# A change to a kernel

A Trainium2 kernel in Tile for eight cores. Each change is traced through the code before it is run; then its result is given, and at the end why.

## The inputs

From the reference program:

~~~python
kernel_name = 'mk_adj_preln_d4_adj_r2_cc2d4e'
~~~

The reference program's inputs, by name, type and shape, before any split over the cores:

~~~text
x: bfloat16 [8, 1024, 128]
adj: bfloat16 [8, 1024, 1024]
L0_gnn_eps: bfloat16 [1]
L0_gnn_W1: bfloat16 [128, 256]
L0_gnn_b1: bfloat16 [256]
L0_gnn_W2: bfloat16 [256, 128]
L0_gnn_b2: bfloat16 [128]
L1_gnn_W: bfloat16 [128, 128]
L1_gnn_b: bfloat16 [128]
L2_gnn_W_q: bfloat16 [128, 128]
L2_gnn_W_k: bfloat16 [128, 128]
L2_gnn_W_v: bfloat16 [128, 128]
L2_gnn_W_e: bfloat16 [8, 1]
L2_gnn_W_o: bfloat16 [128, 128]
L3_gnn_W: bfloat16 [4, 128, 128]
L3_gnn_w1: bfloat16 [4, 128]
L3_gnn_b1: bfloat16 [4]
L3_gnn_w2: bfloat16 [4, 128]
L3_gnn_b2: bfloat16 [4]
L3_gnn_alpha: bfloat16 [4]
L3_gnn_bias: bfloat16 [4, 128]
~~~

## The kernel

This version passes the check below. Parts that the changes do not touch are left out, as marked.

~~~python
import concourse.bass as bass
import concourse.tile as tile
from concourse import mybir
from concourse.masks import make_identity
from concourse.kernels.custom_comms.mesh import tile_mesh_allgather_device
F32 = mybir.dt.float32
BF = mybir.dt.bfloat16
ALU = mybir.AluOpType
ACT = mybir.ActivationFunctionType
AX = mybir.AxisListType
P = 128
NT = 8
N = 1024
D = 128
HW = 512
YA = 514
def input_shard_spec():
    core = ("core_a", "core_b", "hbm")
    return {"x": (core, None, None), "adj": (core, None, None)}
def kernel(tc, ins, outs):
    nc = tc.nc
    out = outs[0]
    from contextlib import ExitStack
    with ExitStack() as st:
        cp = st.enter_context(tc.tile_pool(name="const", bufs=1))
        wk = st.enter_context(tc.tile_pool(name="work", bufs=2))
        sm = st.enter_context(tc.tile_pool(name="small", bufs=4))
        ps = st.enter_context(tc.tile_pool(name="psum", bufs=1, space=bass.MemoryType.PSUM))
        ET_ = mybir.EngineType
        body(ExitStack, gather, tc, nc, ins, out, cp, wk, sm, ps, lambda: tc.manual_schedule(engines={ET_.PE, ET_.Activation, ET_.DVE}))
def body(ExitStack, send, tc, nc, ins, out, cp, wk, sm, ps, manual):
    V, S, G, T = nc.vector, nc.scalar, nc.gpsimd, nc.tensor
    PP = {}
    def psum_phase(name):
        if PP:
            PP["cm"].__exit__(None, None, None)
        PP["cm"] = tc.tile_pool(name=name, bufs=1, space=bass.MemoryType.PSUM)
        PP["p"] = PP["cm"].__enter__()
    psum_phase("psE")
    def big(dt=F32, shape=None):
        return PP["p"].tile(shape or [P, 1024], dt, name="S", tag="S", bufs=3)
    def small(dt=F32, shape=None, tag=None):
        return ps.tile(shape or [P, 512], dt, name="A", tag="A", bufs=2)
    idb = cp.tile([P, P], BF, name="idb")
    make_identity(nc, idb[:])
    ones = cp.tile([P, P], BF, name="ones")
    G.memset(ones[:], 1.0)
    epsc = cp.tile([P, 1], F32, name="epsc")
    V.memset(epsc[:], 1e-5)
    wrm = cp.tile([P, HW], BF, name="wrm")
    V.memset(wrm[:], 0.001)
    S.preload_act_table_set("natural_log_exp_and_others")
    xb = cp.tile([P, NT, D], BF, name="xb", tag="xb")
    xin = ins["x"][0].rearrange("(a p b) d -> p a b d", a=2, p=P, b=4)
    adj = ins["adj"][0].rearrange("(a p b) m -> a b p m", a=2, p=P, b=4)
    adjN = cp.tile([P, NT, N], BF, name="adjN", tag="adjN")
    W1 = cp.tile([P, 256], BF, name="W1")
    W2 = cp.tile([P, 2, D], BF, name="W2")
    L1W = cp.tile([P, D], BF, name="L1W")
    Wqkvo = cp.tile([P, 4, D], BF, name="Wqkvo")
    W3 = cp.tile([P, 4, D], BF, name="W3")
    sv = cp.tile([P, 23], BF, name="sv")
    b2 = cp.tile([P, D], BF, name="b2")
    l1b = cp.tile([P, D], BF, name="l1b")
    biasb = cp.tile([P, 512], BF, name="biasb")
    w12 = cp.tile([P, 2, 4], BF, name="w12")
    def ld(o, i):
        nc.sync.dma_start(out=o, in_=i)
    def lda(t):
        ld(adjN[:, t, :], adj[t // 4, t % 4])
# ... lines 71 to 90 left out
    b12 = cp.tile([P, 8], BF, name="b12")
# ... lines 92 to 98 left out
    xs = cp.tile([P, NT, D], F32, name="xs")
    def ln_bn1(src, t0, nt):
        bss = []
        for t in range(t0, t0 + nt):
            bs = sm.tile([P, 6], F32, name="bs", bufs=9)
            V.bn_stats(out=bs[:], in_=src[:, t, :])
            bss.append(bs)
        return bss
    def ln_ag(bss):
        mv = sm.tile([P, NT, 2], F32, name="mv")
        for k in range(len(bss)):
            V.bn_aggr(out=mv[:, k, :], in_=bss[k][:])
        return mv
    def ln_bn(src, t0, nt):
        return ln_ag(ln_bn1(src, t0, nt))
    def ln_rs(mv, nt):
        lnv = sm.tile([P, NT], F32, name="lnv")
        S.activation(lnv[:, :nt], mv[:, :nt, 1], ACT.Ln, bias=epsc[:])
        rs = sm.tile([P, NT], F32, name="rs")
        S.activation(rs[:, :nt], lnv[:, :nt], ACT.Exp, scale=-0.5)
        return rs
    def ln_nm(mv, rs, t0, nt, extra=None):
        if extra is not None:
            V.tensor_tensor(rs[:, :nt], rs[:, :nt], extra[:, t0:t0 + nt], op=ALU.mult)
        nm = sm.tile([P, NT], F32, name="nm")
        V.scalar_tensor_tensor(nm[:, :nt], mv[:, :nt, 0], -1.0, rs[:, :nt], op0=ALU.mult, op1=ALU.mult)
        return nm
    def ln_apply(dst, src, t0, nt, rs, nm, nact=2):
        ys = []
        for k in range(nt):
            t = t0 + k
            if k < nact:
                S.activation(dst[:, t, 0:D], src[:, t, :], ACT.Relu, bias=nm[:, k:k + 1], scale=rs[:, k:k + 1])
            else:
                y = sm.tile([P, D], F32, name="lny")
                V.tensor_scalar(y[:], src[:, t, :], rs[:, k:k + 1], nm[:, k:k + 1], op0=ALU.mult, op1=ALU.add)
                ys.append((t, y))
        for t, y in ys:
            V.tensor_scalar(dst[:, t, 0:D], y[:], 0.0, None, op0=ALU.max)
    h0 = cp.tile([P, NT, D], BF, name="h0", tag="hA")
    adjT = cp.tile([P, NT, N], BF, name="adjT")
    svf = cp.tile([P, 23], F32, name="svf")
    eps1, we, al = svf[:, 0:1], svf[:, 3:11], svf[:, 11:15]
    b1 = svf[:, 1:3]
    epsI = cp.tile([P, P], BF, name="epsI")
    weI = cp.tile([P, 8, P], BF, name="weI")
    wT = cp.tile([P, 5, D], BF, name="wT")
    o1 = cp.tile([P, 2, N], BF, name="o1", tag="zp")
    h1 = cp.tile([P, NT, D], BF, name="h1")
    h0T = cp.tile([P, N], BF, name="h0T", tag="h0T")
    deg = cp.tile([P, NT], F32, name="deg")
    dpos = cp.tile([P, NT], F32, name="dpos")
    dinv = cp.tile([P, NT], F32, name="dinv")
    amax = cp.tile([P, NT], BF, name="amax")
    G.tensor_copy(out=svf[:, 0:3], in_=sv[:, 0:3])
    G.tensor_tensor(xs[:], xb[:], b2[:].unsqueeze(1).to_broadcast([P, NT, D]), op=ALU.add)
    def colblk(a, t, b):
        return a[:, t, :].rearrange("p (a q b) -> p a b q", a=2, q=P, b=4)[:, b // 4, b % 4, :]
    def Tst(t):
        pt = small(BF, [P, NT, P])
        for b in range(NT):
            T.transpose(pt[:, b, :], colblk(adjN, t, b), idb[:])
        return pt
    def Tev(t, pt):
        if t % 2 == 0:
            S.copy(out=adjT[:, :, t * P:(t + 1) * P], in_=pt[:])
        else:
            V.tensor_copy(out=adjT[:, :, t * P:(t + 1) * P], in_=pt[:])
    pag = big()
    pdb = big(F32, [P, 2, 512])
    pcc = big(F32, [P, NT, D])
    def Ast(c):
        c0 = c * 256
        pa = pag[:, c0:c0 + 256]
        for m in range(NT):
            T.matmul(pa, lhsT=h0[:, m, :], rhs=adjT[:, m, c0:c0 + 256], start=(m == 0), stop=(m == NT - 1))
            if m < 2:
                T.matmul(pag[:, c0 + m * P:c0 + (m + 1) * P], lhsT=h0[:, 2 * c + m, :], rhs=epsI[:], start=False, stop=False, skip_group_check=True)
    def Aev(c):
        c0 = c * 256
        S.copy(out=h0T[:, c0:c0 + 256], in_=pag[:, c0:c0 + 256])
    def Dmm(c):
        for t in (2 * c, 2 * c + 1):
            for m in range(NT):
                T.matmul(pdb[:, 0, t:t + 1], lhsT=adjT[:, m, t * P:(t + 1) * P], rhs=ones[:, 0:1], start=(m == 0), stop=(m == NT - 1))
    def Dst():
        V.tensor_scalar(deg[:], pdb[:, 0, 0:NT], 1.0, None, op0=ALU.add)
        V.tensor_scalar(dpos[:], deg[:], 0.0, None, op0=ALU.is_gt)
        V.tensor_scalar(dinv[:], deg[:], 1e-18, None, op0=ALU.max)
        S.activation(dinv[:], dinv[:], ACT.Ln)
        S.activation(dinv[:], dinv[:], ACT.Exp, scale=-0.5)
    def Dfin():
        V.tensor_tensor(dinv[:], dinv[:], dpos[:], op=ALU.mult)
    def Bst(c):
        c0 = c * 256
        pa = pdb[:, 1, :].rearrange("p (k n) -> p k n", k=2)
        for k in range(2):
            T.matmul(pa[:, k, :], lhsT=W1[:, k * P:(k + 1) * P], rhs=h0T[:, c0:c0 + 256], start=True, stop=True)
        S.activation(o1[:, 0, c0:c0 + 256], pa[:, 0, :], ACT.Relu, bias=b1[:, 0:1])
        V.tensor_scalar(o1[:, 1, c0:c0 + 256], pa[:, 1, :], b1[:, 1:2], 0.0, op0=ALU.add, op1=ALU.max)
    def Cst(c):
        cs = slice(2 * c, 2 * c + 2)
        for t in (2 * c, 2 * c + 1):
            for k in range(2):
                T.matmul(pcc[:, t, :], lhsT=o1[:, k, t * P:(t + 1) * P], rhs=W2[:, k, :], start=(k == 0), stop=(k == 1))
        V.tensor_tensor(xs[:, cs, :], xs[:, cs, :], pcc[:, cs, :], op=ALU.add)
    m4 = cp.tile([P, NT, 64], BF, name="m4")
    mx = {}
    def MxA(t):
        mx[t] = wk.tile([P, 2, 512], BF, name="m1", tag="l1tmp", bufs=1)
        V.tensor_tensor(mx[t][:], adjN[:, t:t + 2, 0:512], adjN[:, t:t + 2, 512:1024], op=ALU.max)
    def MxB(t):
        m2 = wk.tile([P, 2, 256], BF, name="m2", bufs=1)
        V.tensor_tensor(m2[:], mx[t][:, :, 0:256], mx[t][:, :, 256:512], op=ALU.max)
        mx[t] = m2
    def MxC(t):
        m3 = wk.tile([P, 2, 128], BF, name="m3", bufs=1)
        V.tensor_tensor(m3[:], mx[t][:, :, 0:128], mx[t][:, :, 128:256], op=ALU.max)
        mx[t] = m3
    def MxD(t):
        V.tensor_tensor(m4[:, t:t + 2, :], mx[t][:, :, 0:64], mx[t][:, :, 64:128], op=ALU.max)
    qkw = cp.tile([P, 2, 2, 4, 32], BF, name="qkw")
    G.memset(qkw[:], 0.0)
    wTr = wT[:].rearrange("p w (g h d) -> p w g h d", g=2, h=4)
    a1T = cp.tile([P, N], BF, name="a1T", tag="aggT")
    h2 = cp.tile([P, NT, D], BF, name="h2", tag="hA")
    h2T = cp.tile([P, N], BF, name="h2T")
    qk = cp.tile([P, 2, 2, N], BF, name="qk", tag="qk")
    vx = cp.tile([P, NT, 8, 17], BF, name="vx")
    maskT = cp.tile([P, NT, N], BF, name="maskT")
    def mask(j):
        V.tensor_scalar(maskT[:, j, :], adjT[:, j, :], 0.0, None, op0=ALU.not_equal)
    def warm(n, ps_):
        for _ in range(n):
            T.matmul(ps_, lhsT=wrm[:, 0:P], rhs=wrm[:], start=True, stop=True)
    def early():
        warm(8, pdb[:, 1, :])
        p0 = Tst(0)
        p1 = Tst(1)
        m0 = ln_bn(xb, 0, 4)
        s0 = ln_rs(m0, 4)
        m1 = ln_bn(xb, 4, 4)
        n0 = ln_nm(m0, s0, 0, 4)
        ln_apply(h0, xb, 0, 4, s0, n0)
        s1 = ln_rs(m1, 4)
        warm(2, pdb[:, 1, :])
        Tev(0, p0)
        n1 = ln_nm(m1, s1, 4, 4)
        Tev(1, p1)
        ln_apply(h0, xb, 4, 4, s1, n1)
        p2 = Tst(2)
        p3 = Tst(3)
        V.scalar_tensor_tensor(epsI[:], idb[:], eps1, idb[:], op0=ALU.mult, op1=ALU.add)
        Tev(2, p2)
        Tev(3, p3)
        Ast(0)
        p4 = Tst(4)
        Aev(0)
        p5 = Tst(5)
        Tev(4, p4)
        Tev(5, p5)
        Bst(0)
        Ast(1)
        p6 = Tst(6)
        Aev(1)
        Cst(0)
        p7 = Tst(7)
        Tev(6, p6)
        Tev(7, p7)
        Bst(1)
        bA = ln_bn1(xs, 0, 2)
        Ast(2)
        Aev(2)
        Cst(1)
        Dmm(0)
        Bst(2)
        bA += ln_bn1(xs, 2, 2)
        Ast(3)
        Aev(3)
        Dmm(1)
        Cst(2)
        Bst(3)
        Dmm(2)
        Dmm(3)
        bB = ln_bn1(xs, 4, 2)
        Dst()
        mA = ln_ag(bA)
        sA = ln_rs(mA, 4)
# ... lines 287 to 298 left out
        S.copy(out=wT[:], in_=pw[:, 0:5, :])
        pa1 = big()
        def agg1(m):
            for nh in range(2):
                T.matmul(pa1[:, nh * HW:(nh + 1) * HW], lhsT=h1[:, m, :], rhs=adjT[:, m, nh * HW:(nh + 1) * HW], start=(m == 0), stop=(m == NT - 1))
            if m < 7:
                T.matmul(pa1[:, m * P:(m + 1) * P], lhsT=h1[:, m, :], rhs=idb[:], start=False, stop=False, skip_group_check=True)
            if m == 6:
                T.matmul(pa1[:, 7 * P:8 * P], lhsT=h1[:, 7, :], rhs=idb[:], start=False, stop=False, skip_group_check=True)
# ... lines 308 to 318 left out
        S.copy(out=a1T[:, HW:N], in_=pa1[:, HW:N])
        pl1 = big(F32, [P, NT, D])
        def W1st(hf):
            for t in range(hf * 4, hf * 4 + 4):
                T.matmul(pl1[:, t, :], lhsT=a1T[:, t * P:(t + 1) * P], rhs=wT[:, 4, :], start=True, stop=True)
        def l1t(hf, a, b, tmp=None):
            t0 = hf * 4
            if tmp is None:
                tmp = wk.tile([P, 4, D], F32, name="l1tmp", bufs=1)
            for t in range(t0 + a, t0 + b):
                V.scalar_tensor_tensor(tmp[:, t - t0, :], pl1[:, t, :], dinv[:, t:t + 1], l1b[:], op0=ALU.mult, op1=ALU.add)
            return tmp
        def l1x(hf, tmp):
            hs = slice(hf * 4, hf * 4 + 4)
            V.scalar_tensor_tensor(xs[:, hs, :], tmp[:], 0.0, xs[:, hs, :], op0=ALU.max, op1=ALU.add)
# ... lines 334 to 356 left out
    def transpose_rows(dst, src, t0, nt, act=False):
        pt = small(BF, [P, NT, P])
        for t in range(t0, t0 + nt):
            T.transpose(pt[:, t - t0, :], src[:, t, 0:D], idb[:])
        (S.copy if act else V.tensor_copy)(out=dst[:, t0 * P:(t0 + nt) * P], in_=pt[:, :nt, :].rearrange("p a b -> p (a b)"))
    def qkst(hf, g, ws_=(0, 1)):
        sl = slice(hf * HW, (hf + 1) * HW)
        for w in ws_:
            pa = small()
            T.matmul(pa[:], lhsT=qkw[:, w, g].rearrange("p h d -> p (h d)"), rhs=h2T[:, sl], start=True, stop=True)
            if w == 0:
                V.tensor_copy(out=qk[:, g, 0, sl], in_=pa[:])
            else:
                S.copy(out=qk[:, g, 1, sl], in_=pa[:])
    def vst(hf):
        pa = small(F32, [P, 4, 8, 16])
        for q in range(4):
            t = hf * 4 + q
            T.matmul(pa[:, q].rearrange("p h d -> p (h d)"), lhsT=h2T[:, t * P:(t + 1) * P], rhs=wT[:, 2, :], start=True, stop=True)
        V.tensor_copy(out=vx[:, hf * 4:hf * 4 + 4, :, 0:16], in_=pa[:])
    amd = cp.tile([P, NT, P], BF, name="amd", tag="zm")
    amB = cp.tile([P, N], BF, name="amB", tag="h0T")
    dfT = cp.tile([P, NT, N], BF, name="dfT", tag="adjN")
    MT = cp.tile([P, NT, N], BF, name="MT")
    ET = cp.tile([P, NT, N], BF, name="ET")
    W3T = cp.tile([P, 4, D], BF, name="W3T")
    ww1 = cp.tile([P, 4, P], BF, name="ww1")
    ww2 = cp.tile([P, 8], BF, name="ww2")
    rcA = cp.tile([P, 4, 16], F32, name="rcA")
    okf = cp.tile([P, 2, 4, 8], BF, name="okf")
    okr = cp.tile([P, 2, 4, 16], BF, name="okr")
    flag = cp.tile([P, 1], mybir.dt.int32, name="flag")
    fsq = cp.tile([P, 2, 4, 8], F32, name="fsq")
    w3s = cp.tile([P, 4, D], BF, name="w3s")
    w3a = cp.tile([P, 4, D], BF, name="w3a")
    oma = cp.tile([P, 4], F32, name="oma")
    i4 = cp.tile([P, 4, P], BF, name="i4")
    G.tensor_copy(out=i4[:], in_=idb[:].unsqueeze(1).to_broadcast([P, 4, P]))
    row0 = cp.tile([P, P], BF, name="row0")
    G.memset(row0[:], 0.0)
    G.memset(row0[0:1, :], 1.0)
    qI = cp.tile([P, P], BF, name="qI")
    h3 = cp.tile([P, NT, D + 1], BF, name="h3")
    G.memset(h3[:, :, D:D + 1], 1.0)
    h3T = cp.tile([P, N], BF, name="h3T")
    fts = cp.tile([P, NT, 4, D + 1], BF, name="fts")
    rB = cp.tile([P, 4, N], BF, name="rB")
    tj = cp.tile([P, NT, 4], F32, name="tj")
    vj = cp.tile([P, NT, 4], F32, name="vj")
    def w3prep1():
        pw = small(BF, [P, NT, P])
        for h in range(4):
            T.transpose(pw[:, h, :], W3[:, h, :], idb[:])
        V.tensor_copy(out=W3T[:], in_=pw[:, 0:4, :])
    def w3prep2():
        pf = small(F32, [P, 2, 4])
        for w in range(2):
            for h in range(4):
                T.matmul(pf[:, 1 - w, h:h + 1], lhsT=W3T[:, h, :], rhs=w12[:, w, h:h + 1], start=True, stop=True)
        V.tensor_copy(out=ww2[:].rearrange("p (w h) -> p w h", w=2), in_=pf[:])
        G.tensor_copy(out=ww1[:], in_=ww2[:, 4:8].unsqueeze(2).to_broadcast([P, 4, P]))
    def w3prep3():
        G.tensor_scalar(oma[:], al, -1.0, 1.0, op0=ALU.mult, op1=ALU.add)
        for h in range(4):
            G.tensor_scalar(w3s[:, h, :], W3[:, h, :], oma[:, h:h + 1], None, op0=ALU.mult)
    def w3prep4():
        for h in range(4):
            G.tensor_scalar(w3a[:, h, :], W3[:, h, :], al[:, h:h + 1], None, op0=ALU.mult)
        G.tensor_scalar(qI[:], idb[:], 0.25, None, op0=ALU.mult)
    def amx1():
        G.tensor_copy(out=amd[:], in_=amax[:].unsqueeze(2).to_broadcast([P, NT, P]))
    def amx2(hf):
        pm = small()
        for t in range(4):
            T.matmul(pm[:, t * P:(t + 1) * P], lhsT=amd[:, hf * 4 + t, :], rhs=idb[:], start=True, stop=True)
        V.tensor_copy(out=amB[:, hf * HW:(hf + 1) * HW], in_=pm[:])
    def dft(j):
        G.tensor_tensor(dfT[:, j, :], adjT[:, j, :], amB[:], op=ALU.subtract)
    def mtq(j):
        S.activation(MT[:, j, 0:HW], dfT[:, j, 0:HW], ACT.Exp, scale=1e9)
    fill, post = {}, {}
    def at(step, f):
        fill.setdefault(step, []).append(f)
# ... lines 440 to 463 left out
    def epilogue(ih, att):
# ... lines 465 to 472 left out
        aT = wk.tile([P, 4, P], BF, name="aT", bufs=1)
        V.tensor_copy(out=aT[:], in_=pt[:, 0:4, :])
        yield
        po = small(F32, [P, 4, D])
        for q in range(4):
            T.matmul(po[:, q, :], lhsT=aT[:, q, :], rhs=wT[:, 3, :], start=True, stop=True)
        yield
        V.tensor_tensor(xs[:, ts, :], xs[:, ts, :], po[:], op=ALU.add)
        yield
        mv = ln_bn(xs, t0, 4)
        yield
        yield
        rs = ln_rs(mv, 4)
        yield
        nm = ln_nm(mv, rs, t0, 4)
        if last:
            ln_apply(h3, xs, t0, 4, rs, nm, 2)
        else:
            ln_apply(h3, xs, t0, 2, rs, nm, 0)
            yield
            yield
            ln_apply(h3, xs, t0 + 2, 2, rs[:, 2:4], nm[:, 2:4], 0)
            yield
            yield
        G.tensor_scalar(xs[:, ts, :], xs[:, ts, :], -1.0, None, op0=ALU.add)
        yield
        pt = small(BF, [P, NT, P])
        for q in range(4):
            T.transpose(pt[:, q, :], h3[:, t0 + q, 0:D], idb[:])
        yield
        V.tensor_copy(out=h3T[:, cs], in_=pt[:, 0:4, :].rearrange("p a b -> p (a b)"))
        yield
        pf2 = small(F32, [P, 4, 8])
        for q in range(4):
            T.matmul(pf2[:, q, :], lhsT=h3T[:, (t0 + q) * P:(t0 + q + 1) * P], rhs=ww2[:], start=True, stop=False)
            T.matmul(pf2[:, q, :], lhsT=ones[:], rhs=b12[:], start=False, stop=True)
        if last:
            prb = [big(F32, [P, 2, 512]) for _ in range(2)]
            for h in range(4):
                T.matmul(prb[h // 2][:, h % 2, :], lhsT=ww1[:, h, :], rhs=h3T[:, cs], start=True, stop=True)
        yield
        S.activation(vj[:, ts, :], pf2[:, :, 0:4], ACT.Exp, scale=0.2)
        S.activation(tj[:, ts, :], pf2[:, :, 0:4], ACT.Exp, scale=0.8)
        V.tensor_copy(out=fsq[:, ih], in_=pf2[:])
        V.tensor_copy(out=fts[:, ts, :, D:D + 1], in_=vj[:, ts, :].unsqueeze(3))
        yield
        if last:
            pfb = [big(F32, [P, 2, 512])]
        for h in range(4):
            if not last:
                pp = small(F32, [P, 512])
                T.matmul(pp[:], lhsT=ww1[:, h, :], rhs=h3T[:, cs], start=True, stop=True)
                yield
                S.activation(rB[:, h, cs], pp[:], ACT.Exp, scale=0.8)
                yield
        for q in range(4):
            t = t0 + q
            if last:
                if q == 2:
                    yield
                    S.activation(rB[:, 0:2, cs], prb[0][:], ACT.Exp, scale=0.8)
                    S.activation(rB[:, 2:4, cs], prb[1][:], ACT.Exp, scale=0.8)
                    yield
                    pfb.append(big(F32, [P, 2, 512]))
                pp = pfb[q // 2][:, q % 2, :]
            else:
                pt_ = small(F32, [P, 512])
                pp = pt_[:]
            T.matmul(pp, lhsT=h3T[:, t * P:(t + 1) * P], rhs=w3a[:].rearrange("p h d -> p (h d)"), start=True, stop=True)
            if not last:
                yield
                V.tensor_tensor(fts[:, t, :, 0:D], pp.rearrange("p (h d) -> p h d", h=4), vj[:, t, :].unsqueeze(2).to_broadcast([P, 4, D]), op=ALU.mult)
                yield
        if last:
            yield
            for q in range(4):
                V.tensor_tensor(fts[:, t0 + q, :, 0:D], pfb[q // 2][:, q % 2, :].rearrange("p (h d) -> p h d", h=4), vj[:, t0 + q, :].unsqueeze(2).to_broadcast([P, 4, D]), op=ALU.mult)
            yield
    def unit_u(ih, h, jp):
        isl = slice(ih * HW, (ih + 1) * HW)
        u = wk.tile([P, 2, 512], BF, name="u", tag="e", bufs=4)
        for k in range(2):
            V.tensor_scalar(u[:, k, :], rB[:, h, isl], tj[:, jp * 2 + k, h:h + 1], 1.0, op0=ALU.mult, op1=ALU.max)
        return u
    def unit_w(ih, jp, u, name, tag, bufs, pool=False):
        isl = slice(ih * HW, (ih + 1) * HW)
        w = wk.tile([P, 2, 512], BF, name=name, tag=tag, bufs=bufs)
        (G if pool else V).tensor_tensor(w[:], u[:], MT[:, jp * 2:jp * 2 + 2, isl], op=ALU.mult)
        return w
    pre = {}
    def prework(h, jp, pool=False):
        pre[h, jp] = unit_w(0, jp, unit_u(0, h, jp), "wa", "wa", 8, pool)
    mst = ExitStack()
    if True:
        mst.enter_context(manual())
        early()
        xsave = nc.dram_tensor("xsave", [P, NT * D], F32)
        nc.sync.dma_start(out=xsave[:, :], in_=xs[:].rearrange("p t d -> p (t d)"))
        pends = []
        epi = None
        cur = {}
        def flush_av():
            ih, g, j, ws = pends.pop(0)
            if j == 0:
                cur["pA"] = small(F32, [P, 4, 4, 17])
                if g == 0:
                    cur["att"] = wk.tile([P, 4, D], BF, name="att", bufs=1)
            pA, att = cur["pA"], cur["att"]
            for hh in range(4):
                for it in range(4):
                    T.matmul(pA[:, it, hh, :], lhsT=ws[hh // 2][:, hh % 2, it * P:(it + 1) * P], rhs=vx[:, j, g * 4 + hh, :], start=(j == 0 and hh == 0 and it == 0), stop=(j == NT - 1), skip_group_check=True)
            return (ih, g, pA, att) if j == NT - 1 else None
        def normalise(ih, g, pA, att):
            rc = rcA[:, ih * 2 + g, :].rearrange("p (a h o) -> p a h o", a=4, o=1)
            V.reciprocal(rc, pA[:, :, :, 16:17])
            V.tensor_tensor(att[:, :, g * 64:(g + 1) * 64].rearrange("p a (h d) -> p a h d", h=4), pA[:, :, :, 0:16], rc.to_broadcast([P, 4, 4, 16]), op=ALU.mult)
        step = 0
        psum_phase("psM")
        s6 = [PP["p"].tile([P, 512], F32, name="s%d" % k) for k in range(6)]
        def bank(n):
            return s6[n % 6][:]
        for ih in range(2):
            isl = slice(ih * HW, (ih + 1) * HW)
            for g in range(2):
                for j in range(NT):
                    prs = [bank(4 * step + hh) for hh in range(4)]
                    for hh in range(4):
                        T.matmul(prs[hh], lhsT=weI[:, g * 4 + hh, :], rhs=adjT[:, j, isl], start=True, stop=False)
                    for hh in range(4):
                        r = 32 * hh
                        T.matmul(prs[hh], lhsT=qk[r:r + 32, g, 1, j * P:(j + 1) * P], rhs=qk[r:r + 32, g, 0, isl], start=False, stop=True, tile_position=(r, 0))
                    done = flush_av() if len(pends) == 2 else None
                    if epi is not None:
                        next(epi, None)
                    ws = []
                    for pr in range(2):
                        e = wk.tile([P, 2, 512], BF, name="e", tag="e", bufs=4)
                        for k in range(2):
                            S.activation(e[:, k, :], prs[pr * 2 + k], ACT.Exp)
                        if pr == 0:
                            if epi is not None and next(epi, 1) == 1:
                                epi = None
                            if done:
                                normalise(*done)
                                if done[1] == 1:
                                    epi = epilogue(done[0], done[3])
                            for f in fill.get(step, []):
                                f()
                        w = wk.tile([P, 2, 512], BF, name="w", tag="w", bufs=6)
                        V.tensor_tensor(w[:], e[:], maskT[:, j, isl].unsqueeze(1).to_broadcast([P, 2, 512]), op=ALU.mult)
                        ws.append(w)
                    pends.append((ih, g, j, ws))
                    for f in post.get(step, []):
                        f()
                    step += 1
        flush_av()
        for _ in epi or ():
            pass
        normalise(*flush_av())
        epi = epilogue(1, cur["att"])
        def mt(j):
            sl_ = slice(0, N) if j >= 4 else slice(HW, N)
            S.activation(MT[:, j, sl_], dfT[:, j, sl_], ACT.Exp, scale=1e9)
        psum_phase("psF")
        todo = [(h, jp) for h in range(4) for jp in range(2)][5:]
        next(epi)
        for j in range(6):
            mt(j)
        next(epi)
        next(epi)
        wps = big(F32, [P, 2, 512])
        warm(8, wps[:, 0, :])
        u0 = unit_u(0, *todo[0])
        next(epi)
        next(epi)
        next(epi)
        next(epi)
        pre[todo[0]] = unit_w(0, todo[0][1], u0, "wa", "wa", 8)
        next(epi)
        next(epi)
        u1 = unit_u(0, *todo[1])
        next(epi)
        next(epi)
        pre[todo[1]] = unit_w(0, todo[1][1], u1, "wa", "wa", 8)
        next(epi)
        u2 = unit_u(0, *todo[2])
        pre[todo[2]] = unit_w(0, todo[2][1], u2, "wa", "wa", 8)
        next(epi)
        next(epi)
        mt(6)
        mt(7)
        for _ in epi:
            pass
        base = cp.tile([P, NT, 4, D], BF, name="base", tag="qk")
        gs = {}
        GT = cp.tile([P, N], BF, name="GT", tag="aggT")
        yb = cp.tile([P, 2, YA], BF, name="yb", tag="xb")
        G.memset(yb[:, 0, 4 * D:YA], 0.0)
        off = [0, 129, 512, 641]
        for j in range(NT):
            S.activation(ET[:, j, :], dfT[:, j, :], ACT.Exp)
        def view4(pz):
            return pz[:].rearrange("p (b f) -> p b f", b=2)[:, :, 0:258].rearrange("p b (q f) -> p b q f", q=2)
        def g1(ih):
            pg = big()
            gs["pg", ih] = pg
            for j in range(NT):
                for q in range(4):
                    t = ih * 4 + q
                    T.matmul(pg[:, off[q]:off[q] + 129], lhsT=ET[:, j, t * P:(t + 1) * P], rhs=h3[:, j, :], start=(j == 0 and q in (0, 2)), stop=(j == NT - 1), skip_group_check=True)
        def g2(ih):
            pg = gs["pg", ih]
            rg = sm.tile([P, 2, 2, 1], F32, name="rg")
            V.reciprocal(rg[:], view4(pg)[:, :, :, 128:129])
            gn = wk.tile([P, 4, D], BF, name="gn", bufs=1)
            V.tensor_tensor(gn[:].rearrange("p (b q) d -> p b q d", b=2), view4(pg)[:, :, :, 0:128], rg[:].to_broadcast([P, 2, 2, 128]), op=ALU.mult)
            gs["gn", ih] = gn
        def g3(ih):
            pt = small(BF, [P, NT, P])
            for q in range(4):
                T.transpose(pt[:, q, :], gs["gn", ih][:, q, :], idb[:])
            S.copy(out=GT[:, ih * HW:(ih + 1) * HW], in_=pt[:, 0:4, :].rearrange("p a b -> p (a b)"))
        def g4(ih, q):
            t = ih * 4 + q
            pb = small()
            T.matmul(pb[:], lhsT=GT[:, t * P:(t + 1) * P], rhs=w3s[:].rearrange("p h d -> p (h d)"), start=True, stop=False)
            T.matmul(pb[:], lhsT=row0[:], rhs=biasb[:], start=False, stop=False)
            T.matmul(pb[:], lhsT=h3T[:, t * P:(t + 1) * P], rhs=i4[:].rearrange("p h d -> p (h d)"), start=False, stop=True)
            S.copy(out=base[:, t].rearrange("p h d -> p (h d)"), in_=pb[:])
        zps = {}
        gd = {}
        def chk1():
            G.tensor_tensor(fsq[:], fsq[:], fsq[:], op=ALU.mult)
            G.tensor_scalar(okf[:], fsq[:], 784.0, None, op0=ALU.is_le)
            G.tensor_scalar(okr[:, 0], rcA[:], 1e30, None, op0=ALU.is_le)
            G.tensor_scalar(okr[:, 1], rcA[:], 1e-30, None, op0=ALU.is_ge)
        def chk2():
            pf = small(F32, [P, 256])
            T.matmul(pf[:, 0:64], lhsT=ones[:], rhs=okf[:].rearrange("p a q c -> p (a q c)"), start=True, stop=True)
            T.matmul(pf[:, 64:192], lhsT=ones[:], rhs=okr[:].rearrange("p a q c -> p (a q c)"), start=True, stop=True)
            gd["pf"] = pf
        def chk3():
            tot = sm.tile([P, 1], F32, name="tot")
            V.reduce_sum(tot[0:1, :], gd["pf"][0:1, 0:192], axis=AX.X)
            V.tensor_scalar(yb[0:1, 0, 4 * D:4 * D + 1], tot[0:1, :], 24576.0, None, op0=ALU.is_equal)
        def fin1(ih, h):
            pz = zps["pz", ih, h]
            sc = sm.tile([P, 2, 2, 1], F32, name="sc")
            V.reciprocal(sc[:], view4(pz)[:, :, :, 128:129])
            zs = wk.tile([P, 4, D], BF, name="zs", bufs=3)
            for q in range(4):
                S.activation(zs[:, q, :], pz[:, off[q]:off[q] + 128], ACT.Copy, scale=sc[:, q // 2, q % 2, :])
            zps["zs", ih, h] = zs
        def fin2(ih, h):
            z = wk.tile([P, 4, D], BF, name="z")
            V.tensor_tensor(z[:], zps["zs", ih, h][:], base[:, ih * 4:ih * 4 + 4, h, :], op=ALU.add)
            ez = wk.tile([P, 4, D], BF, name="ez")
            S.activation(ez[:], z[:], ACT.Exp)
            zps["z", ih, h], zps["ez", ih, h] = z, ez
        def fin3(ih, h):
            if h == 0:
                zps["p"] = cp.tile([P, 4, 4, D], BF, name="zp", tag="zp", bufs=1)
                zps["m"] = cp.tile([P, 4, 4, D], BF, name="zm", tag="zm", bufs=1)
                zps["y"] = small()
            zp, zm, py = zps["p"], zps["m"], zps["y"]
            V.tensor_scalar(zp[:, h], zps["z", ih, h][:], 0.0, None, op0=ALU.max)
            V.tensor_scalar(zm[:, h], zps["ez", ih, h][:], 1.0, None, op0=ALU.min)
            T.matmul(py[:], lhsT=qI[:], rhs=zp[:, h].rearrange("p q d -> p (q d)"), start=(h == 0), stop=False)
            T.matmul(py[:], lhsT=qI[:], rhs=zm[:, h].rearrange("p q d -> p (q d)"), start=False, stop=(h == 3))
            if h == 3:
                for k in range(0, 4, 2 if ih else 4):
                    e_ = k + 2 if ih else 4
                    V.tensor_tensor(yb[:, ih, k * D:e_ * D].rearrange("p (q d) -> p q d", d=D), xs[:, ih * 4 + k:ih * 4 + e_, :], py[:, k * D:e_ * D].rearrange("p (q d) -> p q d", d=D), op=ALU.add)
        cnt = {}
        def main1(ih, h, jp):
            if (ih, h) not in cnt:
                cnt[ih, h] = 0
                zps["pz", ih, h] = big()
            n_ = cnt[ih, h]
            cnt[ih, h] += 1
            pz = zps["pz", ih, h]
            w = W[ih, h, jp]
            for k in range(2):
                j = jp * 2 + k
                for q in range(4):
                    T.matmul(pz[:, off[q]:off[q] + 129], lhsT=w[:, k, q * P:(q + 1) * P], rhs=fts[:, j, h, :], start=(n_ == 0 and k == 0 and q in (0, 2)), stop=(n_ == 3 and k == 1), skip_group_check=True)
        def slow():
# ... lines 760 to 776 left out
            def scol():
                turn[0] += 1
                return scb[:, turn[0] % 2, :]
            def soft_av(sc, rhs, m):
                mx = sm.tile([P, 1], F32, name="mx")
# ... lines 782 to 784 left out
                ssum = sm.tile([P, 1], F32, name="ssum")
                S.activation(ef, sc, ACT.Exp, bias=mx[:], accum_out=ssum[:])
                V.reciprocal(ssum[:], ssum[:])
                pt = small(BF, [P, NT, P])
# ... lines 789 to 795 left out
            def natural(t):
                V.tensor_copy(out=ap_.rearrange("p (a b q) -> p a b q", a=2, b=4), in_=aN[:, t, :].rearrange("p (a q b) -> p a b q", a=2, q=P, b=4))
# ... lines 798 to 804 left out
                        hs = slice(hf * HW, (hf + 1) * HW)
                        pss = small()
                        T.matmul(pss[:], lhsT=qs_[r:r + 32, g, 0, t * P:(t + 1) * P], rhs=qs_[r:r + 32, g, 1, hs], start=True, stop=True, tile_position=(r, 0))
                        V.scalar_tensor_tensor(sc[:, hs], ap_[:, hs], we[:, h:h + 1], pss[:], op0=ALU.mult, op1=ALU.add)
                    V.tensor_tensor(sc, sc, bd, op=ALU.add)
                    po, rc = soft_av(sc, lambda j: vx[:, j, h, 0:16], 16)
                    V.tensor_scalar(att[:, t, h * 16:(h + 1) * 16], po[:, 0:16], rc[:], None, op0=ALU.mult)
            for hf in range(2):
                ts = slice(hf * 4, hf * 4 + 4)
                pt = small(BF, [P, NT, P])
                for q in range(4):
                    T.transpose(pt[:, q, :], att[:, hf * 4 + q, :], idb[:])
                aT = xt[:, 0:HW].rearrange("p (q d) -> p q d", q=4)
                V.tensor_copy(out=aT, in_=pt[:, 0:4, :])
                po = small(F32, [P, 4, D])
                for q in range(4):
                    T.matmul(po[:, q, :], lhsT=aT[:, q, :], rhs=wT[:, 3, :], start=True, stop=True)
                V.tensor_tensor(xs[:, ts, :], xs[:, ts, :], po[:], op=ALU.add)
                mv = ln_bn(xs, hf * 4, 4)
                rs = ln_rs(mv, 4)
                nm = ln_nm(mv, rs, hf * 4, 4)
                ln_apply(h3, xs, hf * 4, 4, rs, nm, 4)
                V.tensor_scalar(xs[:, ts, :], xs[:, ts, :], -1.0, None, op0=ALU.add)
                pt = small(BF, [P, NT, P])
                for q in range(4):
                    T.transpose(pt[:, q, :], h3[:, hf * 4 + q, 0:D], idb[:])
                V.tensor_copy(out=h3T[:, hf * HW:(hf + 1) * HW], in_=pt[:, 0:4, :].rearrange("p a b -> p (a b)"))
            f1c = sm.tile([P, NT, 4], F32, name="f1c", bufs=1)
            pf = small(F32, [P, NT, 4])
            for t in range(NT):
                T.matmul(pf[:, t, :], lhsT=h3T[:, t * P:(t + 1) * P], rhs=ww2[:, 4:8], start=True, stop=False)
                T.matmul(pf[:, t, :], lhsT=ones[:], rhs=b12[:, 0:4], start=False, stop=True)
            V.tensor_copy(out=f1c[:], in_=pf[:])
            w2r = ww1
            V.tensor_copy(out=w2r[:], in_=ww2[:, 0:4].unsqueeze(2).to_broadcast([P, 4, P]))
            amf = sm.tile([P, NT], F32, name="amf", bufs=1)
            V.tensor_copy(out=amf[:], in_=amax[:])
            for t in range(NT):
                pa = small()
                T.matmul(pa[:], lhsT=h3T[:, t * P:(t + 1) * P], rhs=w3a[:].rearrange("p h d -> p (h d)"), start=True, stop=True)
                V.tensor_copy(out=fts[:, t, :, 0:D], in_=pa[:].rearrange("p (h d) -> p h d", h=4))
            for t in range(NT):
                pg = small()
                for j in range(NT):
                    T.matmul(pg[:, 0:129], lhsT=ET[:, j, t * P:(t + 1) * P], rhs=h3[:, j, :], start=(j == 0), stop=(j == NT - 1))
                rg = sm.tile([P, 1], F32, name="ssum")
                V.reciprocal(rg[:], pg[:, 128:129])
                V.tensor_scalar(xt[:, 0:D], pg[:, 0:D], rg[:], None, op0=ALU.mult)
                pt = small(BF, [P, NT, P])
                T.transpose(pt[:, 0, :], xt[:, 0:D], idb[:])
                V.tensor_copy(out=GT[:, t * P:(t + 1) * P], in_=pt[:, 0, :])
                g4(t // 4, t % 4)
            for t in range(NT):
                natural(t)
                V.tensor_scalar(bd, ap_, amf[:, t:t + 1], 1e9, op0=ALU.subtract, op1=ALU.mult)
                ya = scb[:, 2, 0:D]
                for h in range(4):
                    sc = scol()
                    for hf in range(2):
                        hs = slice(hf * HW, (hf + 1) * HW)
                        pss = small()
                        T.matmul(pss[:], lhsT=w2r[:, h, :], rhs=h3T[:, hs], start=True, stop=True)
                        V.tensor_scalar(sc[:, hs], pss[:], f1c[:, t, h:h + 1], None, op0=ALU.add)
                    V.scalar_tensor_tensor(sc, sc, 0.2, sc, op0=ALU.mult, op1=ALU.max)
                    V.tensor_tensor(sc, sc, bd, op=ALU.add)
                    po, rc = soft_av(sc, lambda j: fts[:, j, h, 0:D], D)
                    z = sm.tile([P, D], F32, name="zsl", tag="lny")
                    V.scalar_tensor_tensor(z[:], po[:, 0:D], rc[:], base[:, t, h, :], op0=ALU.mult, op1=ALU.add)
                    z2 = sm.tile([P, D], F32, name="z2", tag="lny")
                    V.tensor_scalar(z2[:], z[:], 0.0, None, op0=ALU.min)
                    S.activation(z2[:], z2[:], ACT.Exp)
                    V.scalar_tensor_tensor(z[:], z[:], 0.0, z2[:], op0=ALU.max, op1=ALU.add)
                    V.scalar_tensor_tensor(ya, z[:], 0.25, ya if h else xs[:, t, :], op0=ALU.mult, op1=ALU.add)
                V.tensor_copy(out=yb[:, t // 4, (t % 4) * D:(t % 4 + 1) * D], in_=ya)
        W = {(0, h, jp): pre[h, jp] for h in range(4) for jp in range(2)}
        U0 = [(0, 1, 2, 1), (0, 0, 2, 0), (0, 0, 3, 0), (0, 1, 3, 0), (0, 3, 2, 1), (0, 2, 2, 0), (0, 2, 3, 0), (0, 3, 3, 0)]
        U1 = [(0, 0, 1), (0, 1, 0), (1, 0, 1), (0, 2, 0), (0, 3, 0), (2, 0, 1), (1, 1, 0), (3, 0, 1), (1, 2, 0), (1, 3, 0), (2, 1, 0), (2, 2, 0), (2, 3, 0), (3, 1, 0), (3, 2, 0), (3, 3, 0)]
        units = U0 + [(1,) + u_ for u_ in U1]
        ev = {}
        def at3(pos, f, *a_):
            ev.setdefault(pos, []).append(lambda: f(*a_))
        at3(1, main1, 0, 0, 0)
        at3(1, main1, 0, 0, 1)
        at3(2, main1, 0, 0, 2)
        at3(3, main1, 0, 0, 3)
        at3(3, main1, 0, 1, 0)
        at3(3, main1, 0, 1, 1)
        at3(4, main1, 0, 1, 3)
        at3(4, main1, 0, 1, 2)
        at3(5, fin1, 0, 0)
        at3(5, g1, 0)
        at3(2, chk1)
        at3(6, chk2)
        at3(7, chk3)
        at3(6, fin1, 0, 1)
        at3(6, main1, 0, 2, 0)
        at3(6, main1, 0, 2, 1)
        at3(6, main1, 0, 2, 2)
        at3(7, g2, 0)
        at3(7, main1, 0, 2, 3)
        at3(8, main1, 0, 3, 0)
        at3(8, main1, 0, 3, 1)
        at3(8, g3, 0)
        at3(9, fin1, 0, 2)
        at3(9, main1, 0, 3, 3)
        at3(9, main1, 0, 3, 2)
        for q in range(4):
            at3(9, g4, 0, q)
        at3(10, g1, 1)
        at3(11, fin2, 0, 0)
        at3(11, fin1, 0, 3)
        at3(12, fin3, 0, 0)
        at3(12, fin2, 0, 1)
        at3(12, g2, 1)
        at3(13, fin3, 0, 1)
        at3(13, fin2, 0, 2)
        at3(13, g3, 1)
        at3(14, fin3, 0, 2)
        at3(14, fin2, 0, 3)
        at3(15, fin3, 0, 3)
        for q in range(4):
            at3(15 + q // 2, g4, 1, q)
        p0 = len(U0)
        last_pos = {}
        for i, (h, jp, pool) in enumerate(U1):
            p_ = p0 + i + 1
            if not pool:
                at3(p_, main1, 1, h, jp)
                last_pos[h] = p_
        for h in range(4):
            p_ = last_pos[h]
            at3(p_, main1, 1, h, 0)
            d_ = 2 if h < 3 else 1
            at3(p_ + d_, fin1, 1, h)
            at3(p_ + d_ + 1 + (h < 3), fin2, 1, h)
            at3(p_ + d_ + 2 + (h < 3), fin3, 1, h)
        pu = None
        n = 0
        while n < len(units) or pu is not None or ev:
            if n < len(units):
                u_ = units[n]
                nu = (u_, unit_u(*u_[:3]))
            else:
                nu = None
            if pu is not None:
                (ih, h, jp, pool), u = pu
                W[ih, h, jp] = unit_w(ih, jp, u, "wb", "wa", 8, True) if pool and ih else unit_w(ih, jp, u, "w3", "w", 6, bool(pool))
            pu = nu
            for f in ev.pop(n, []):
                f()
            if n == 16:
                every = cp.tile([P, 8, YA + 4 * D], BF, name="every", tag="adjN")
                eA = every[:].rearrange("p r f -> p (r f)")[:, 0:8 * YA].rearrange("p (r f) -> p r f", r=8)
                eB = [every[:].rearrange("p r f -> p (r f)")[:, 8 * (YA + k * 2 * D):8 * (YA + (k + 1) * 2 * D)].rearrange("p (r f) -> p r f", r=8) for k in range(2)]
                send(tc, nc, out, yb[:, 0, :], eA, 0)
            if n == 22:
                tot = sm.tile([P, 1], F32, name="tot")
                V.reduce_sum(tot[0:1, :], eA[0:1, :, 4 * D:4 * D + 1].rearrange("p r o -> p (r o)"), axis=AX.X)
                V.tensor_copy(out=flag[0:1, :], in_=tot[0:1, :])
            n += 1
    mst.close()
    PP["cm"].__exit__(None, None, None)
    good = nc.values_load(flag[0:1, 0:1], min_val=0, max_val=8)
    with tc.If(good != 8, preferred_fallthrough_block=False):
        slow()
        send(tc, nc, out, yb[:, 0, :], eA, 0)
    send(tc, nc, out, yb[:, 1, 0:4 * D], eB, 1)
def gather(tc, nc, out, src, dst, a):
    pieces = [(slice(0, 4), dst, src)] if a == 0 else [(slice(2 * k, 2 * k + 2), dst[k], src[:, k * 2 * D:(k + 1) * 2 * D]) for k in range(2)]
    with tc.collective(replica_groups=[list(range(8))], shared_outs=[d_ for _, d_, _ in pieces], sems=len(pieces)) as cc:
        incs = [cc.remote_dma_broadcast_einops(d_, s_, remote_sem=sem, repeat="R P F -> S P R F") for (_, d_, s_), sem in zip(pieces, cc.sems)]
        for (_, d_, _), sem, inc in zip(pieces, cc.sems, incs):
            cc.wait_inc(sem, inc, acquire=[d_])
    ov = out.rearrange("r (a p b) d -> a p r b d", a=2, p=P, b=4)
    for b, d_, _ in pieces:
        w = (b.stop - b.start) * D
        for r in range(2):
            nc.sync.dma_start(out=ov[a][:, r * 4:r * 4 + 4, b].rearrange("p r b d -> p r (b d)"), in_=d_[:, r * 4:r * 4 + 4, 0:w])
~~~

## The check

Each version is built for the chip and then run in the instruction-level simulator with its race detector on. The run must end, and the outputs must be finite and agree with the reference within bounds. A version can fail by a data race, a semaphore race, a deadlock, NaN or inf, wrong values, a read of memory that it has not written, or a refusal by the build. The simulator fills memory that was never written with NaN and refuses most reads of bytes that still belong to an earlier tile. Tile gives a tile its slot at its first write; tiles of one tag take their slots in the order in which the code first writes them, while other ready work may be reordered; a deadlock over slots is found when the kernel is built.

## Change 1, to the kernel above

~~~diff
--- before.py
+++ after.py
@@ -208,7 +208,7 @@
         mx[t] = wk.tile([P, 2, 512], BF, name="m1", tag="l1tmp", bufs=1)
         V.tensor_tensor(mx[t][:], adjN[:, t:t + 2, 0:512], adjN[:, t:t + 2, 512:1024], op=ALU.max)
     def MxB(t):
-        m2 = wk.tile([P, 2, 256], BF, name="m2", bufs=1)
+        m2 = wk.tile([P, 2, 256], BF, name="m2", tag="aT", bufs=1)
         V.tensor_tensor(m2[:], mx[t][:, :, 0:256], mx[t][:, :, 256:512], op=ALU.max)
         mx[t] = m2
     def MxC(t):
@@ -550,7 +550,7 @@
             yield
     def unit_u(ih, h, jp):
         isl = slice(ih * HW, (ih + 1) * HW)
-        u = wk.tile([P, 2, 512], BF, name="u", tag="e", bufs=4)
+        u = wk.tile([P, 2, 512], BF, name="u", tag="e", bufs=5)
         for k in range(2):
             V.tensor_scalar(u[:, k, :], rB[:, h, isl], tj[:, jp * 2 + k, h:h + 1], 1.0, op0=ALU.mult, op1=ALU.max)
         return u
@@ -606,7 +606,7 @@
                         next(epi, None)
                     ws = []
                     for pr in range(2):
-                        e = wk.tile([P, 2, 512], BF, name="e", tag="e", bufs=4)
+                        e = wk.tile([P, 2, 512], BF, name="e", tag="e", bufs=5)
                         for k in range(2):
                             S.activation(e[:, k, :], prs[pr * 2 + k], ACT.Exp)
                         if pr == 0:
@@ -638,10 +638,15 @@
         next(epi)
         for j in range(6):
             mt(j)
+        for j in range(4):
+            S.activation(ET[:, j, :], dfT[:, j, :], ACT.Exp)
         next(epi)
         next(epi)
         wps = big(F32, [P, 2, 512])
         warm(8, wps[:, 0, :])
+        early_w = {}
+        for h_ in (0, 1):
+            early_w[0, h_, 2] = unit_w(0, 2, unit_u(0, h_, 2), "w3", "w", 6, True)
         u0 = unit_u(0, *todo[0])
         next(epi)
         next(epi)
@@ -669,7 +674,7 @@
         yb = cp.tile([P, 2, YA], BF, name="yb", tag="xb")
         G.memset(yb[:, 0, 4 * D:YA], 0.0)
         off = [0, 129, 512, 641]
-        for j in range(NT):
+        for j in range(4, NT):
             S.activation(ET[:, j, :], dfT[:, j, :], ACT.Exp)
         def view4(pz):
             return pz[:].rearrange("p (b f) -> p b f", b=2)[:, :, 0:258].rearrange("p b (q f) -> p b q f", q=2)
@@ -877,53 +882,54 @@
                     V.scalar_tensor_tensor(ya, z[:], 0.25, ya if h else xs[:, t, :], op0=ALU.mult, op1=ALU.add)
                 V.tensor_copy(out=yb[:, t // 4, (t % 4) * D:(t % 4 + 1) * D], in_=ya)
         W = {(0, h, jp): pre[h, jp] for h in range(4) for jp in range(2)}
-        U0 = [(0, 1, 2, 1), (0, 0, 2, 0), (0, 0, 3, 0), (0, 1, 3, 0), (0, 3, 2, 1), (0, 2, 2, 0), (0, 2, 3, 0), (0, 3, 3, 0)]
+        W.update(early_w)
+        U0 = [(0, 0, 3, 0), (0, 1, 3, 0), (0, 3, 2, 1), (0, 2, 2, 0), (0, 2, 3, 0), (0, 3, 3, 0)]
         U1 = [(0, 0, 1), (0, 1, 0), (1, 0, 1), (0, 2, 0), (0, 3, 0), (2, 0, 1), (1, 1, 0), (3, 0, 1), (1, 2, 0), (1, 3, 0), (2, 1, 0), (2, 2, 0), (2, 3, 0), (3, 1, 0), (3, 2, 0), (3, 3, 0)]
         units = U0 + [(1,) + u_ for u_ in U1]
         ev = {}
         def at3(pos, f, *a_):
             ev.setdefault(pos, []).append(lambda: f(*a_))
-        at3(1, main1, 0, 0, 0)
-        at3(1, main1, 0, 0, 1)
-        at3(2, main1, 0, 0, 2)
-        at3(3, main1, 0, 0, 3)
-        at3(3, main1, 0, 1, 0)
-        at3(3, main1, 0, 1, 1)
-        at3(4, main1, 0, 1, 3)
-        at3(4, main1, 0, 1, 2)
-        at3(5, fin1, 0, 0)
-        at3(5, g1, 0)
-        at3(2, chk1)
-        at3(6, chk2)
-        at3(7, chk3)
-        at3(6, fin1, 0, 1)
-        at3(6, main1, 0, 2, 0)
-        at3(6, main1, 0, 2, 1)
-        at3(6, main1, 0, 2, 2)
-        at3(7, g2, 0)
-        at3(7, main1, 0, 2, 3)
-        at3(8, main1, 0, 3, 0)
-        at3(8, main1, 0, 3, 1)
-        at3(8, g3, 0)
-        at3(9, fin1, 0, 2)
-        at3(9, main1, 0, 3, 3)
-        at3(9, main1, 0, 3, 2)
+        at3(0, main1, 0, 0, 0)
+        at3(0, main1, 0, 0, 1)
+        at3(0, main1, 0, 0, 2)
+        at3(1, main1, 0, 0, 3)
+        at3(1, main1, 0, 1, 0)
+        at3(1, main1, 0, 1, 1)
+        at3(2, main1, 0, 1, 3)
+        at3(2, main1, 0, 1, 2)
+        at3(3, fin1, 0, 0)
+        at3(3, g1, 0)
+        at3(0, chk1)
+        at3(4, chk2)
+        at3(5, chk3)
+        at3(4, fin1, 0, 1)
+        at3(4, main1, 0, 2, 0)
+        at3(4, main1, 0, 2, 1)
+        at3(4, main1, 0, 2, 2)
+        at3(5, g2, 0)
+        at3(5, main1, 0, 2, 3)
+        at3(6, main1, 0, 3, 0)
+        at3(6, main1, 0, 3, 1)
+        at3(6, g3, 0)
+        at3(7, fin1, 0, 2)
+        at3(7, main1, 0, 3, 3)
+        at3(7, main1, 0, 3, 2)
         for q in range(4):
-            at3(9, g4, 0, q)
-        at3(10, g1, 1)
-        at3(11, fin2, 0, 0)
-        at3(11, fin1, 0, 3)
-        at3(12, fin3, 0, 0)
-        at3(12, fin2, 0, 1)
-        at3(12, g2, 1)
-        at3(13, fin3, 0, 1)
-        at3(13, fin2, 0, 2)
-        at3(13, g3, 1)
-        at3(14, fin3, 0, 2)
-        at3(14, fin2, 0, 3)
-        at3(15, fin3, 0, 3)
+            at3(7, g4, 0, q)
+        at3(8, g1, 1)
+        at3(9, fin2, 0, 0)
+        at3(9, fin1, 0, 3)
+        at3(10, fin3, 0, 0)
+        at3(10, fin2, 0, 1)
+        at3(10, g2, 1)
+        at3(11, fin3, 0, 1)
+        at3(11, fin2, 0, 2)
+        at3(11, g3, 1)
+        at3(12, fin3, 0, 2)
+        at3(12, fin2, 0, 3)
+        at3(13, fin3, 0, 3)
         for q in range(4):
-            at3(15 + q // 2, g4, 1, q)
+            at3(13 + q // 2, g4, 1, q)
         p0 = len(U0)
         last_pos = {}
         for i, (h, jp, pool) in enumerate(U1):
@@ -952,12 +958,12 @@
             pu = nu
             for f in ev.pop(n, []):
                 f()
-            if n == 16:
+            if n == 14:
                 every = cp.tile([P, 8, YA + 4 * D], BF, name="every", tag="adjN")
                 eA = every[:].rearrange("p r f -> p (r f)")[:, 0:8 * YA].rearrange("p (r f) -> p r f", r=8)
                 eB = [every[:].rearrange("p r f -> p (r f)")[:, 8 * (YA + k * 2 * D):8 * (YA + (k + 1) * 2 * D)].rearrange("p (r f) -> p r f", r=8) for k in range(2)]
                 send(tc, nc, out, yb[:, 0, :], eA, 0)
-            if n == 22:
+            if n == 20:
                 tot = sm.tile([P, 1], F32, name="tot")
                 V.reduce_sum(tot[0:1, :], eA[0:1, :, 4 * D:4 * D + 1].rearrange("p r o -> p (r o)"), axis=AX.X)
                 V.tensor_copy(out=flag[0:1, :], in_=tot[0:1, :])
~~~

### Trace

1. The hunks, in order.
 - `MxB`: `m2`, `[P, 2, 256]` BF, 1024 B, moves to tag `aT` of pool `wk` with bufs=1. It now shares one slot with the epilogue's `aT`, `[P, 4, P]` BF, 1024 B.
 - `unit_u` and the attention `e`: tag `e` goes from 4 to 5 slots of 2048 B.
 - After `mt(0..5)`: `ET[:, 0:4, :]` is written earlier, on ScalarE.
 - After `warm(8, wps...)`: `early_w` builds u and w for (0, 0, 2) and (0, 1, 2), with u in tag `e` and w in tag `w`. It reads `rB`, `tj[:, 4:6, h]` and `MT[:, 4:6, 0:512]`.
 - The later ET loop becomes `range(4, NT)`.
 - `W.update(early_w)`: U0 shrinks from 8 units to 6, and the `at3` positions move two earlier.
 - The send moves from n == 16 to 14 and the flag from n == 22 to 20.

2. Tag `aT`. Could a live `m2` block `aT`, or the reverse? `m2` is written by `MxB` and last read by `MxC`. `aT` is written in the epilogue and last read by the four `po` matmuls. The calls of `MxB` and `MxC` lie in left-out lines, so their interleaving with epilogue 0 is not visible. `dfT` takes the `adjN` slot, so every `MxA` must precede `dft`, which limits the lateness of the chain. Sizes agree. Nothing printed shows a cycle, and this place stays open.

3. Space. Growth is 2048 B for `e`, less 1024 B for `m2`, so 1024 B net.
 - With 32 B rounding, the printed `cp` tiles add up to 156800 B. The six largest tags are `adjN` 16416 (through `every`), `adjT`, `maskT`, `MT` and `ET` at 16384 each, and `fts` 8256.
 - The old `wk` is 2048 + 1024 + 512 + 1024 + 1024 + 8192 + 16384 + 12288 + 1024 + 3072 + 2048 + 2048 = 50688 B.
 - `sm` is about 3776 B, of which `lny` takes 2048.
 - The old total is 211264 B and the new one 212288 B. The Trainium skill's page on SBUF gives about 208 KiB usable, about 212,800 B. The printed tiles fit with about 500 B to spare; without the `m2` merge they would have been about 500 B over. Tiles in left-out lines could still matter, but nothing printed shows an overflow.

4. ET moved earlier. Does `dfT[:, 0:4, :]` hold data at that point? `mt(j)` for j = 0..3 reads `dfT[:, j, 512:1024]` just before on the same engine, and `mtq` reads the lower halves, with `dft(j)` as writer of the whole row. The new loop reads the same rows through the same tile, so Tile orders it after `dft`. ET is a `cp` tile of its own tag and is fully written once the second loop covers 4..7. This closes.

5. `early_w`, operand by operand. The call is `unit_w(0, 2, unit_u(0, h_, 2), "w3", "w", 6, True)` for h_ = 0 and 1. In `unit_u`, ih = 0 gives `isl` = 0:512, and the loop runs k = 0, 1 with `tj[:, jp * 2 + k, h:h + 1]`, so it reads `tj[:, 4, h]` and `tj[:, 5, h]`.
 - `rB[:, h, 0:512]` comes from epilogue 0, which has ended by then.
 - `MT[:, 4:6, 0:512]` comes from `mt(4)` and `mt(5)`, where `sl_` is `slice(0, N)`, just above. This is written.
 - `tj` needs a separate look.

6. Who writes `tj[:, 4:6, :]`, and is it before this read? The only printed writer is `S.activation(tj[:, ts, :], pf2[:, :, 0:4], ACT.Exp, scale=0.8)` in `epilogue`. `t0` and `ts` are set in left-out lines, but their use fixes them: the transposes read `h3[:, t0 + q, 0:D]` for four q, there is one epilogue per ih, and `pre` uses tj tiles 0..3 (jp 0 and 1) before epilogue 1 has reached tj. So epilogue 0 writes `tj[:, 0:4]` and epilogue 1 writes `tj[:, 4:8]`.

7. Position of epilogue 1 at the inserted read. `epi = epilogue(1, cur["att"])` is created after the attention loop. One `next(epi)` precedes the `mt` loop and two follow the new ET loop, so 3 advances have been made. The printed yields ahead of the tj line on the `last` path are:
 - after the `aT` copy (1), after `po` (2), after the `xs` add (3), two after `ln_bn` (4, 5);
 - after `ln_rs` (6), after the `xs` -1 (7), after the transposes (8), after the `h3T` copy (9), after `pf2` (10).

 The tj write runs on the 11th advance at the earliest; hidden yields only push it later.

8. Is there any order that saves the read? At trace time the read of `tj[:, 4:6]` comes before the write. Tile takes dependencies from access history, so the later write becomes a write-after-read that waits for the read, never the reverse. The data needed is `pf2` from `h3T` of rows 512..1023, which needs the residual add and layer norm that advance 3 has only begun. So `V.tensor_scalar(u[:, k, :], rB[...], tj[:, 4, 0:1], 1.0, ...)` takes a scalar from bytes that nothing has written. `tj` has its own name and tag in `cp` with one buffer, so no earlier kernel tile filled columns 4..5.

9. Contrast with the neighbours: does `u0` have the same fault? `todo` is `[...][5:]` of pairs with jp in range(2): (2, 1), (3, 0), (3, 1). These read tj tiles 0..3 only. The old U0 units with jp = 2 ran after `for _ in epi: pass`, when tj was complete. The move alone creates the bad read.

10. The shifted schedule, briefly. Units now finish at n = index + 1: (0,0,3) at 1, (0,1,3) at 2, (0,3,2) at 3, (0,2,2) at 4, (0,2,3) at 5, (0,3,3) at 6. The `main1` calls sit at 1, 2, 7, 4, 5, 7, none before its w. `main1(0, 0, 2)` at 0 and `main1(0, 1, 2)` at 2 take the early tiles. `fin3(0, 3)` at 13 completes `yb[:, 0]` before the send at 14, and `chk3` at 5 precedes it as well. The flag at 20 follows the send. These close.

11. Slots for the early tiles: tag `e` needs one u at a time, and tag `w` holds two w, released by `main1` at 0 and 2, while attention's w tiles are all consumed by the two closing `flush_av` calls. No cycle is seen.

12. Weighing. The first fault met, on every schedule, is the read of `tj[:, 4:6, 0]` in the first `early_w` unit, at least eight advances before its only writer. It is a read of never-written memory; the NaN fill there would be a consequence, as would wrong weights for (0, 0, 2) and (0, 1, 2). The open places in steps 2 and 3 rest on unseen lines and rank below. The forecast is a failure by a read of unwritten memory.

Verdict before the run: it reads memory that it has not written, or goes out of bounds (chance of passing: 3 in 100).

### Result

The version read memory that it had not written, or went out of bounds.

~~~text
concourse.bass_interp.WorkerFailure: Worker process crashed during simulation: 1 (exit code 1), 2 (exit code 1), 3 (exit code 1), 4 (exit code 1), 5 (exit code 1), 6 (exit code 1), 7 (exit code 1), 8 (exit code 1)
Worker 1 raised RuntimeError: Attempt to read data for sbuf tensor tj_228 (id: 68) accessed memory that's uninitialized
(The other workers' errors are in this exception's `raised`, and on stderr.)
~~~

## Trying a fix

Steps 6 to 8 found this fault: the uninitialized `tj_228` is `tj`, read at `tj[:, 4:6]` by the `early_w` units ahead of epilogue 1. A repair needs that writer first; after `for _ in epi:`, it has certainly run, whatever the left-out yields.

~~~diff
--- before.py
+++ after.py
@@ -645,7 +645,4 @@
         wps = big(F32, [P, 2, 512])
         warm(8, wps[:, 0, :])
-        early_w = {}
-        for h_ in (0, 1):
-            early_w[0, h_, 2] = unit_w(0, 2, unit_u(0, h_, 2), "w3", "w", 6, True)
         u0 = unit_u(0, *todo[0])
         next(epi)
@@ -669,4 +666,7 @@
         for _ in epi:
             pass
+        early_w = {}
+        for h_ in (0, 1):
+            early_w[0, h_, 2] = unit_w(0, 2, unit_u(0, h_, 2), "w3", "w", 6, True)
         base = cp.tile([P, NT, 4, D], BF, name="base", tag="qk")
         gs = {}
~~~

Both early units now follow the last write of `tj`, and still precede `W.update(early_w)` and `main1(0, 0, 2)` at position 0. No tile grows. Tag `w` holds two early tiles, and its seventh claim, (0, 2, 3) at n = 5, follows the release of (0, 0, 2). The shifted schedule keeps its order. The remaining risk is a second fault in the shared `aT` slot or the earlier send that the crash hid; it weighs little. Chance of passing: 90 in 100.

The patched version passed the check.

The run confirms that the early units work after `for _ in epi: pass`; it was not made on a chip. This is a cure: the writer now comes first. It gives up building the two units during epilogue 1, while the earlier schedule stays. By the printed yields the spot before `mt(6)`, after 14 advances, would also follow the write on advance 11, but left-out yields could move that, and no run tested it.

## Why change 1 failed

The bytes of a tile that a VectorE instruction reads must be written, in the order in which the code issues its instructions, before that read. Tile takes dependencies from access history, so a write issued later waits for the read and cannot feed it; the rule comes from there. Before the change, the units with jp = 2 ran from `U0`, after epilogue 1 had ended, and that position protected the same `unit_u`.

A chip would be harmed (not run): the weights for tiles 4 and 5 would come from leftover bytes, and `chk1` tests `fsq` and `rcA`, not `tj`.

The trace in hindsight. The forecast was right. Steps 6 and 7 decided it: the epilogue that writes tiles 4..7, and, by the printed yields, 3 advances against 11, a gap of 8; the recount agrees. Step 8 is false in "layer norm that advance 3 has only begun": by the printed yields advance 3 ends after the `xs` add, and `ln_bn` starts on advance 4. Step 1 is also false in "the `at3` positions move two earlier" for `main1(0, 0, 0)` and `main1(0, 0, 1)`, which move from 1 to 0; nothing turned on it.

Step 6 rested on the left-out `t0`, and steps 2 and 3 left doubts on unseen lines. The patched version keeps `m2` in tag `aT`, five `e` slots, the split ET loops and the shifted schedule, which settles those doubts for the check. Step 3's sums recount to 211264 and 212288.

To carry over. When a unit of work is moved earlier among the advances of a generator, work out for each tile index it reads which generator writes it, and count the yields before that write against the advances already made.
